# Gated long-convolution attention block followed by a routed mixture-of-experts feed-forward block

A Trainium2 kernel in raw Bass, and a series of changes to it. Each change is traced through the code, then its result is given.

The kernel first runs four groups of four batch entries: ScalarE and VectorE normalise rows, TensorE and VectorE form the convolution attention, and the router picks six of 32 experts per token while Pool scatters token rows into per-expert lists in DRAM. In the same groups a shared expert writes its result to SHOUT_AT in work, and the sync block stores it to sums[0], raising shared_free after each store. Then 128 tiles of 128 list rows pass through a pipeline over work: load_tile fetches a row slot, TensorE does xT, gate_up, hT and down, VectorE applies the routing weight in times, and copy_y places the result for add_tile. Pool adds each result by an indirect accumulating DMA into sums[0] or sums[1] by tile parity. The engines run from separate blocks, and counted semaphores such as t_wstep, t_h, t_y_copied and t_added order every reuse of a buffer.

## The inputs

The reference program's inputs, by name, type and shape:

~~~text
x: float32 [16, 128, 256]
ctx_2048: float32 [16, 128, 256]
g_xattn: float32 [1]
g_ffn: float32 [1]
L0_xattn_ssm_kernel: float32 [16, 256]
L0_xattn_D: float32 [16]
L0_ffn_w_router: float32 [256, 32]
L0_ffn_corr_bias: float32 [32]
L0_ffn_gate_w: float32 [32, 256, 176]
L0_ffn_up_w: float32 [32, 256, 176]
L0_ffn_down_w: float32 [32, 176, 256]
L0_ffn_sh_gate_w: float32 [256, 352]
L0_ffn_sh_up_w: float32 [256, 352]
L0_ffn_sh_down_w: float32 [352, 256]
~~~

## The kernel

This version passes the check below. Parts that the changes do not touch are left out, as marked.

~~~python
import numpy as np
import concourse.bass as bass
from concourse import mybir
from contextlib import ExitStack
P = 128
B, HD, L = 16, 128, 256
NH, DH = 16, 8
BLK = L // P
GB = 4
NG = B // GB
HALF = NH // 2
NP = DH * (DH + 1) // 2
PAIR_AT = [sum(DH - k for k in range(d)) for d in range(DH)]
E, TOPK = 32, 6
NGRP, TOPG = 8, 4
EPG = E // NGRP
M = 176
MH = M // 2
SHM = 2 * M
T = B * HD
KC = L // P
NT = T * TOPK // P + E
LIST = T
ROW = L + 1 + E
TOK_AT, SCORE_AT = L, L + 1
EARLY = 24
EPS = 1e-5
WGU_E = KC * 2 * M
WD_E = 2 * L
WD_AT = E * WGU_E
ARENA = WD_AT + E * WD_E
CTX_AT = EARLY * WGU_E
TOE_AT = CTX_AT + NG * BLK * HD * GB
PROD_AT = TOE_AT + NH * L
PROD_H = BLK * HALF * NP * GB
CONV_AT = PROD_AT + 2 * PROD_H
CONV_H = HALF * BLK * NP * GB
Z_AT = CONV_AT + 2 * CONV_H
Z_SIZE = HALF * BLK * DH * DH * GB
WIDE_AT = Z_AT + Z_SIZE - 3 * P
assert Z_AT + Z_SIZE <= ARENA
WORK = BLK * 4 * GB * P
X2T_AT, SILU_AT, HS_AT = 0, 1024, 1024 + 2 * SHM
HST_AT = HS_AT + 2 * SHM
SHOUT_AT = HST_AT + 4 * P
assert SHOUT_AT + GB * L <= WORK
NX = 4
XT_AT = NX * ROW
SG_AT = XT_AT + 2 * L
H_AT = SG_AT + 2 * M
HT_AT = H_AT + 2 * M
Y_AT = HT_AT + 2 * L
TW_AT = Y_AT + NX * L
assert TW_AT + NX <= WORK
def build(nc, x, ctx_t, toeplitz, g_xattn, g_ffn, skip_d, w_router, corr_bias,
          w_gu, w_down, sh_gu, sh_down, out):
    fp32, bf16, u32, i32 = mybir.dt.float32, mybir.dt.bfloat16, mybir.dt.uint32, mybir.dt.int32
    ALU = mybir.AluOpType
    ACT = mybir.ActivationFunctionType
    AX = mybir.AxisListType.X
    lists = nc.dram_tensor("expert_lists", ((E + 1) * LIST, ROW), fp32, kind="Internal").ap()
    sums = [nc.dram_tensor(f"token_sums{i}", (T + P, L), fp32, kind="Internal").ap() for i in range(2)]
    ctx = ExitStack()
    with ctx:
        def sb(name, shape, dt=fp32):
            return ctx.enter_context(nc.sbuf_tensor(name, shape, dt))
        def sem(name):
            return ctx.enter_context(nc.semaphore(name))
        arena = sb("arena", [P, ARENA])
        work = sb("work", [P, WORK])
        rows = sb("rows", [P, B, L])
        shgu_sb = sb("shgu_sb", [P, KC, 2 * SHM])
# ... lines 73 to 86 left out
        lane = lane_dump[:, 0:1]
        dump = lane_dump[:, 1:2]
        tok_id = sb("tok_id", [P, B])
        iota_e = sb("iota_e", [P, E])
        list_at = sb("list_at", [P, E])
        tile_at = sb("tile_at", [P, T // P])
        earlier = sb("earlier", [P, NGRP, NGRP])
        slots = sb("slots", [P, GB, DH], u32)
        stats = sb("stats", [P, GB, 6])
        moments = sb("moments", [P, GB, 2])
        newton = sb("newton", [P, 3, GB])
        norm = sb("norm", [P, 2, GB])
        tile_row = sb("tile_row", [P, NT], i32)
        tile_exp = sb("tile_exp", [P, NT], i32)
        tile_dump = sb("tile_dump", [P, NT])
        dest = sb("dest", [P, NX], u32)
        bank = [ctx.enter_context(nc.psum_tensor(f"bank{i}", [P, 512], fp32)) for i in range(8)]
        def win(t, at, dims, parts=P):
            return bass.AP(t, at, [[int(np.prod(t.shape[1:])), parts]] + [list(d) for d in dims])
        ctx_v = win(arena, CTX_AT, [[BLK * HD * GB, NG], [HD * GB, BLK], [DH * GB, NH], [1, DH * GB]])
        toe_v = win(arena, TOE_AT, [[L, NH], [1, L]])
        wgu_v = win(arena, 0, [[1, E * WGU_E]])
        wd_v = win(arena, WD_AT, [[1, E * WD_E]], parts=MH)
        inputs_in = sem("inputs_in")
        consts_done = sem("consts_done")
        iota_done = sem("iota_done")
        toe_done = sem("toe_done")
        tanh_done = sem("tanh_done")
        blank_done = sem("blank_done")
        blanks_stored = sem("blanks_stored")
        vstep = sem("vector_steps")
        ln1_done, xn_ready, qT_ready, q_ready = sem("ln1_done"), sem("xn_ready"), sem("qT_ready"), sem("q_ready")
        products_ready, conv_ready, conv_copied = sem("products_ready"), sem("conv_ready"), sem("conv_copied")
        pairs_summed, attn_ready, ln2_done = sem("pairs_summed"), sem("attn_ready"), sem("ln2_done")
        x2_ready, x2T_ready, x2T_copied = sem("x2_ready"), sem("x2T_ready"), sem("x2T_copied")
        logits_ready, scores_ready = sem("logits_ready"), sem("scores_ready")
        mask_ready, rank_ready, slots_ready = sem("mask_ready"), sem("rank_ready"), sem("slots_ready")
        scattered, payload_free, shared_free = sem("scattered"), sem("payload_free"), sem("shared_free")
        gate_ready, silu_ready, sh_h_ready = sem("gate_ready"), sem("silu_ready"), sem("sh_h_ready")
        sh_hT_ready, sh_hT_copied = sem("sh_hT_ready"), sem("sh_hT_copied")
        sh_ready, sh_copied, sh_stored = sem("sh_ready"), sem("sh_copied"), sem("sh_stored")
        counts_ready, meta_ready, meta_spread, tables_ready = (
            sem("counts_ready"), sem("meta_ready"), sem("meta_spread"), sem("tables_ready"))
        early_in, late_in = sem("early_weights_in"), sem("late_weights_in")
        t_loaded = [sem(f"tile_loaded{i}") for i in range(NX)]
        t_xT, t_xT_copied, t_gu, t_silu, t_h = sem("t_xT"), sem("t_xT_copied"), sem("t_gu"), sem("t_silu"), sem("t_h")
        t_hT, t_hT_copied, t_y, t_y_copied = sem("t_hT"), sem("t_hT_copied"), sem("t_y"), sem("t_y_copied")
        t_wstep = sem("t_weight_steps")
        t_added = [sem(f"tile_added{i}") for i in range(2)]
        sums_in = [sem(f"sums_in{i}") for i in range(NG)]
        f_added, f_done = sem("final_added"), sem("final_done")
        out_stored = sem("out_stored")
        ctx.enter_context(nc.allow_low_precision(reason="small whole numbers, exact in bfloat16"))
        held = sem("held")
        block = ctx.enter_context(nc.Block())
        def added(t, u):
            return (t // 2 + 1) * 16 if isinstance(t, int) else (t - u % 2) * 8 + 16
        INPUTS = 16 * 11
        V = 59
        @block.sync
        def _(sp):
            sp.dma_start(rows[:, :, :], x.rearrange("b p l -> p b l")).then_inc(inputs_in, 16)
            sp.dma_start(win(arena, CTX_AT, [[BLK * HD * GB, NG], [1, BLK * HD * GB]]),
                         ctx_t.rearrange("g p n -> p g n")).then_inc(inputs_in, 16)
            sp.dma_start(toe_v, toeplitz).then_inc(inputs_in, 16)
            sp.dma_start(gates[:, 0:1], g_xattn.partition_broadcast(P)).then_inc(inputs_in, 16)
            sp.dma_start(gates[:, 1:2], g_ffn.partition_broadcast(P)).then_inc(inputs_in, 16)
            sp.dma_start(skip_sb[:, :], skip_d.partition_broadcast(P)).then_inc(inputs_in, 16)
            sp.dma_start(bias_sb[:, :], corr_bias.partition_broadcast(P)).then_inc(inputs_in, 16)
            sp.dma_start(router_sb[:, :, :], w_router.rearrange("(c p) e -> p c e", p=P)).then_inc(inputs_in, 16)
            sp.dma_start(shgu_sb[:, :, 0:SHM], sh_gu[0].rearrange("(c p) m -> p c m", p=P)).then_inc(inputs_in, 16)
            sp.dma_start(shgu_sb[:, :, SHM:2 * SHM], sh_gu[1].rearrange("(c p) m -> p c m", p=P)).then_inc(inputs_in, 16)
            sp.dma_start(shd_sb[:, :, :], sh_down.rearrange("(c p) n -> p c n", p=MH)).then_inc(inputs_in, 16)
            sp.wait_ge(blank_done, 1)
            sp.dma_start(bass.AP(lists.tensor, 0, [[ROW, P], [LIST * ROW, E + 1], [1, ROW]]),
                         win(blank, 0, [[0, E + 1], [1, ROW]])).then_inc(blanks_stored, 16)
            sp.dma_start(sums[1].rearrange("(n p) c -> p n c", p=P),
                         win(blank, 0, [[0, T // P + 1], [1, L]])).then_inc(blanks_stored, 16)
            sp.dma_start(sums[0][T:T + P, :], blank[:, 0:L]).then_inc(blanks_stored, 16)
            sp.dma_start(win(arena, 0, [[1, EARLY * WGU_E]]), w_gu[:, 0:EARLY * WGU_E]).then_inc(early_in, 16)
            sp.sem_inc(shared_free, 1)
            with sp.Fori(0, NG) as g:
                sp.wait_ge(sh_copied, g * GB + GB)
                sp.dma_start(sums[0].rearrange("(n p) c -> p n c", p=P)[:, bass.ds(g * GB, GB), :],
                             win(work, SHOUT_AT, [[L, GB], [1, L]])).then_inc(sh_stored, 16)
                sp.wait_ge(sh_stored, g * 16 + 16)
                sp.sem_inc(shared_free, 1)
            sp.wait_ge(pairs_summed, 2 * NG)
            sp.dma_start(win(arena, EARLY * WGU_E, [[1, (E - EARLY) * WGU_E]]),
                         w_gu[:, EARLY * WGU_E:E * WGU_E]).then_inc(late_in, 16)
            sp.wait_ge(tables_ready, 1)
            sp.dma_start(wd_v, w_down).then_inc(late_in, 16)
            sp.wait_ge(t_added[0], 16 * (NT // 2))
            sp.wait_ge(t_added[1], 16 * (NT // 2))
            for c in range(NG):
                for i in range(2):
                    sp.dma_start(win(arena, (2 * c + i) * GB * L, [[L, GB], [1, L]]),
                                 sums[i].rearrange("(n p) c -> p n c", p=P)[:, c * GB:(c + 1) * GB, :]
                                 ).then_inc(sums_in[c], 16)
            for c in range(NG):
# ... lines 187 to 191 left out
        def _(pool):
            step = [0]
            def link(ins):
                step[0] += 1
                ins.then_inc(iota_done, 1)
                pool.wait_ge(iota_done, step[0])
            iota_i = win(work, 0, [[1, 1 + E]]).bitcast(i32)
            nc.gpsimd.memset(ident[:, :], 0.0)
            nc.gpsimd.memset(before_b[:, :], 0.0)
# ... lines 201 to 212 left out
            link(nc.gpsimd.tensor_copy(iota_e[:, :], iota_i[:, 1:33]))
            nc.gpsimd.tensor_scalar(dump[:, :], lane[:, :], float(T), None, ALU.add)
            nc.gpsimd.tensor_scalar(list_at[:, :], iota_e[:, :], float(LIST), None, ALU.mult)
            link(nc.gpsimd.tensor_scalar(tile_at[:, :], iota_e[:, 0:T // P], float(P), None, ALU.mult))
            link(nc.gpsimd.tensor_scalar(tok_id[:, :], tile_at[:, :], lane[:, 0:1], None, ALU.add))
            nc.gpsimd.memset(blank[:, :], 0.0).then_inc(consts_done, 1)
            pool.wait_ge(consts_done, 1)
            nc.gpsimd.tensor_copy(blank[:, TOK_AT:TOK_AT + 1], dump[:, :]).then_inc(blank_done, 1)
            pool.wait_ge(blanks_stored, 48)
            pool.sem_inc(payload_free, 1)
            with pool.Fori(0, NG) as g:
                pool.wait_ge(slots_ready, g + 1)
                pool.sem_inc(held, 1)
                for b in range(GB):
                    for k in range(TOPK):
                        nc.gpsimd.indirect_dma_start(
                            lists, bass.IndirectOffsetOnAxis(ap=slots[:, b, k:k + 1], axis=0),
                            payload[:, b, :], None).then_inc(scattered, 16)
                pool.wait_ge(scattered, (g + 1) * (GB * TOPK * 16))
                pool.sem_inc(payload_free, 1)
            def add_tile(t, u):
                pool.wait_ge(t_y_copied, t + 1)
                pool.wait_ge(t_wstep, t + 1)
                if not (isinstance(t, int) and t < 2):
                    pool.wait_ge(t_added[u % 2], added(t - 2, u))
                pool.sem_inc(held, 1)
                nc.gpsimd.indirect_dma_start(
                    sums[u % 2], bass.IndirectOffsetOnAxis(ap=dest[:, u:u + 1], axis=0),
                    win(work, Y_AT + u * L, [[1, L]]), None,
                    compute_op=ALU.add).then_inc(t_added[u % 2], 16)
            pool.wait_ge(sh_stored, 16 * NG)
            for t in range(4):
                add_tile(t, t % 4)
            with pool.Fori(1, NT // 4) as n:
                for u in range(4):
                    add_tile(n * 4 + u, u)
        @block.scalar
        def _(act):
            act.wait_ge(inputs_in, INPUTS)
            nc.scalar.activation(gates[:, :], gates[:, :], ACT.Tanh).then_inc(tanh_done, 1)
            with act.Fori(0, NG) as g:
                act.wait_ge(ln1_done, g + 1)
                act.sem_inc(held, 1)
                for b in range(GB):
                    last = nc.scalar.activation(win(work, b * L, [[1, L]]), rows[:, bass.ds(g * GB + b, 1), :],
                                                ACT.Identity, bias=norm[:, 1, b:b + 1], scale=norm[:, 0, b:b + 1])
                last.then_inc(xn_ready, 1)
                for p in range(2):
                    act.wait_ge(qT_ready, g * 2 + p + 1)
                    for b in range(2):
                        last = nc.scalar.copy(
                            win(q_sb, 2 * p + b, [[DH * GB, BLK], [BLK * DH * GB, NH], [GB, DH]]),
                            win(bank[p], b * L, [[P, BLK], [DH, NH], [1, DH]]))
                last.then_inc(q_ready, 1)
                for h in range(NH):
                    act.wait_ge(conv_ready, g * NH + h + 1)
                    nc.scalar.copy(win(arena, CONV_AT + h * BLK * NP * GB, [[1, BLK * NP * GB]]),
                                   bank[2 + h % 2][:, 0:BLK * NP * GB]).then_inc(conv_copied, 1)
                act.wait_ge(ln2_done, g + 1)
                act.wait_ge(payload_free, g + 1)
                act.sem_inc(held, 1)
                for b in range(GB):
                    last = nc.scalar.activation(payload[:, b, 0:L], rows[:, bass.ds(g * GB + b, 1), :],
                                                ACT.Identity, bias=norm[:, 1, b:b + 1], scale=norm[:, 0, b:b + 1])
                last.then_inc(x2_ready, 1)
                for p in range(2):
                    act.wait_ge(x2T_ready, g * 2 + p + 1)
                    nc.scalar.copy(win(work, X2T_AT + p * 512, [[1, 512]]), bank[p][:, :]).then_inc(x2T_copied, 1)
                act.wait_ge(logits_ready, g + 1)
                nc.scalar.activation(payload[:, :, SCORE_AT:ROW], win(bank[4], 0, [[E, GB], [1, E]]),
                                     ACT.Sigmoid).then_inc(scores_ready, 1)
                def shared_silu(b):
                    act.wait_ge(gate_ready, g * GB + b + 1)
                    nc.scalar.activation(win(work, SILU_AT + b % 2 * SHM, [[1, SHM]]), bank[5][:, 0:SHM],
                                         ACT.Silu).then_inc(silu_ready, 1)
                for b in range(GB):
                    shared_silu(b)
                    act.wait_ge(sh_hT_ready, g * GB + b + 1)
                    nc.scalar.copy(win(work, HST_AT, [[1, 512]], parts=MH), bank[7][0:MH, :]).then_inc(sh_hT_copied, 1)
                    act.wait_ge(sh_ready, g * GB + b + 1)
                    nc.scalar.copy(win(work, SHOUT_AT + b * L, [[1, L]]), bank[2 + b % 2][:, 0:L]).then_inc(sh_copied, 1)
            act.wait_ge(tables_ready, 1)
            act.wait_ge(payload_free, NG + 1)
            act.wait_ge(sh_stored, 16 * NG)
            def load_tile(t, u):
                first = act.value_load(tile_row[0:1, bass.ds(t, 1)], min_val=0, max_val=E * LIST)
                if not (isinstance(t, int) and t < NX):
                    act.wait_ge(t_wstep, t - NX + 1)
                    act.wait_ge(t_xT, t - NX + 1)
                act.dma_start(win(work, u * ROW, [[1, ROW]]), lists[bass.ds(first, P), :]).then_inc(t_loaded[u], 16)
            def copy_xT(t, u):
                act.wait_ge(t_xT, t + 1)
                nc.scalar.copy(win(work, XT_AT + u % 2 * L, [[1, L]]), bank[u % 2][:, 0:L]).then_inc(t_xT_copied, 1)
            def silu(t, u):
                act.wait_ge(t_gu, t + 1)
                nc.scalar.activation(win(work, SG_AT + u % 2 * M, [[1, M]]), bank[2 + u % 2][:, 0:M],
                                     ACT.Silu).then_inc(t_silu, 1)
            def copy_y(t, u):
                act.wait_ge(t_y, t + 1)
                if not (isinstance(t, int) and t < NX):
                    act.wait_ge(t_added[u % 2], added(t - NX, u))
                nc.scalar.copy(win(work, Y_AT + u * L, [[1, L]]), bank[6 + u % 2][:, 0:L]).then_inc(t_y_copied, 1)
            def tile_step(t, u, lo=0, hi=NT):
                if not isinstance(t, int) or t + 1 < NT:
                    copy_xT(t + 1, (u + 1) % 4)
                if not isinstance(t, int) or t + 3 < NT and t >= 1:
                    load_tile(t + 3, (u + 3) % 4)
                if not isinstance(t, int) or t < NT:
                    silu(t, u)
                if not isinstance(t, int) or t >= 2:
                    copy_y(t - 2, (u + 2) % 4)
            for t in range(4):
                load_tile(t, t)
            copy_xT(0, 0)
            for t in range(4):
                tile_step(t, t)
            with act.Fori(1, NT // 4 - 1) as n:
                for u in range(4):
                    tile_step(n * 4 + u, u)
# ... lines 332 to 334 left out
        def _(dve):
            count = [0]
            dve.wait_ge(inputs_in, INPUTS)
            dve.wait_ge(iota_done, 5)
            nc.vector.tensor_tensor(win(arena, Z_AT, [[P, NH], [1, P]]), win(ident, 0, [[0, NH], [1, P]]),
                                    win(skip_sb, 0, [[1, NH], [0, P]]), ALU.mult).then_inc(toe_done, 1)
            dve.wait_ge(toe_done, 1)
            toe_diag = win(arena, TOE_AT, [[L, NH], [1, P]])
            nc.vector.tensor_tensor(toe_diag, toe_diag, win(arena, Z_AT, [[P, NH], [1, P]]), ALU.add).then_inc(toe_done, 1)
            dve.wait_ge(tanh_done, 1)
            with dve.Fori(0, NG) as g:
                count[0] = 0
                def link(ins, hold=False):
                    count[0] += 1
                    ins.then_inc(vstep, 1)
                    dve.wait_ge(vstep, g * V + count[0])
                    if hold:
                        dve.sem_inc(held, 1)
                def layernorm(done):
                    for b in range(GB):
                        last = nc.vector.bn_stats(stats[:, b, :], rows[:, bass.ds(g * GB + b, 1), :].rearrange("p a l -> p (a l)"))
                    link(last, hold=True)
                    for b in range(GB):
                        last = nc.vector.bn_aggr(moments[:, b, :], stats[:, b, :])
                    link(last)
                    v, y, z = newton[:, 0, :], newton[:, 1, :], newton[:, 2, :]
                    link(nc.vector.tensor_scalar(v, moments[:, :, 1], EPS, None, ALU.add))
                    link(nc.vector.tensor_scalar(y.bitcast(i32), v.bitcast(i32), -0.5, float(0x5F3759DF),
                                                 ALU.mult, ALU.add))
                    for n in range(4):
                        link(nc.vector.tensor_tensor(z, y, y, ALU.mult))
                        link(nc.vector.scalar_tensor_tensor(z, z, -0.5, v, ALU.mult, ALU.mult))
                        r = norm[:, 0, :] if n == 3 else y
                        link(nc.vector.scalar_tensor_tensor(r, z, 1.5, y, ALU.add, ALU.mult))
                    nc.vector.scalar_tensor_tensor(norm[:, 1, :], moments[:, :, 0], -1.0, norm[:, 0, :],
                                                   ALU.mult, ALU.mult).then_inc(done, 1)
                layernorm(ln1_done)
                for s in range(2):
                    for d in range(DH):
                        n = (DH - d) * GB
                        c = ctx_v[:, bass.ds(g, 1), :, s * HALF:(s + 1) * HALF, :].rearrange("p a k h n -> p (a k) h n")
                        last = nc.vector.tensor_tensor(
                            win(arena, PROD_AT + s * PROD_H + PAIR_AT[d] * GB,
                                [[HALF * NP * GB, BLK], [NP * GB, HALF], [1, n]]),
                            c[:, :, :, 0:n], c[:, :, :, d * GB:d * GB + n], ALU.mult)
                    last.then_inc(products_ready, 1)
                dve.wait_ge(q_ready, g + 1)
                HB = HALF * BLK
                for s in range(2):
                    dve.wait_ge(conv_copied, g * NH + (s + 1) * HALF)
                    for d in range(DH):
                        y = win(arena, CONV_AT + s * CONV_H + PAIR_AT[d] * GB, [[NP * GB, HB], [GB, DH - d], [1, GB]])
                        for i0, z0 in ((0, d * GB), (d, d * DH * GB)) if d else ((0, 0),):
                            last = nc.vector.tensor_tensor(
                                win(arena, Z_AT + z0, [[DH * DH * GB, HB], [(DH + 1) * GB, DH - d], [1, GB]]),
                                y, win(q_sb, s * HB * DH * GB + i0 * GB, [[DH * GB, HB], [GB, DH - d], [1, GB]]),
                                ALU.mult)
                    link(last)
                    if s == 0:
                        dve.wait_ge(shared_free, g + 1)
                    ZH = DH * DH * GB
                    for k in range(BLK):
                        for i in range(4):
                            z = [win(arena, Z_AT + k * ZH + ii * DH * GB, [[BLK * ZH, HALF], [GB, DH], [1, GB]])
                                 for ii in (i, i + 4)]
                            last = nc.vector.tensor_tensor(
                                win(work, (k * 4 + i) * GB * P + s * HALF * DH, [[DH, HALF], [1, DH], [P, GB]]),
                                z[0], z[1], ALU.add)
                    last.then_inc(pairs_summed, 1)
                    dve.wait_ge(pairs_summed, g * 2 + s + 1)
                for p in range(2):
                    dve.wait_ge(attn_ready, g * 2 + p + 1)
                    r = rows[:, bass.ds(g * GB + 2 * p, 2), :].rearrange("p b l -> p (b l)")
                    last = nc.vector.scalar_tensor_tensor(r, bank[p][:, :], gates[:, 0:1], r, ALU.mult, ALU.add)
                link(last, hold=True)
                layernorm(ln2_done)
                dve.wait_ge(scores_ready, g + 1)
                nc.vector.tensor_copy(payload[:, :, TOK_AT], tok_id[:, bass.ds(g * GB, GB)])
                at = [Z_AT]
                def tmp(*shape):
                    n = int(np.prod(shape))
                    o = at[0]
                    at[0] += n
                    return o
                def flat(o, n, step=1):
                    return win(arena, o, [[step, n]])
                scores = payload[:, :, SCORE_AT:ROW]
                sfc = tmp(GB, E)
# ... lines 423 to 468 left out
                for b in range(GB):
                    ins = nc.vector.tensor_tensor(seen_b[:, b + 1, :], seen_b[:, b, :], mask_b[:, b, :], ALU.add)
                    link(ins) if b + 1 < GB else ins.then_inc(mask_ready, 1)
                dve.wait_ge(mask_ready, g + 1)
                dve.wait_ge(rank_ready, g + 1)
                nc.vector.tensor_copy(seen_b[:, 0, :], seen_b[:, GB, :])
                place = tmp(GB, E)
# ... lines 476 to 483 left out
                for b in range(GB):
                    dve.wait_ge(silu_ready, g * GB + b + 1)
                    nc.vector.tensor_tensor(win(work, HS_AT + b % 2 * SHM, [[1, SHM]]),
                                            win(work, SILU_AT + b % 2 * SHM, [[1, SHM]]), bank[6][:, 0:SHM],
# ... lines 488 to 490 left out
            def chain(ins):
                base[0] += 1
                ins.then_inc(vstep, 1)
                dve.wait_ge(vstep, base[0])
            at = [Z_AT]
            def tmp(n):
                at[0] += n
                return at[0] - n
            def flat(o, n=1):
                return win(arena, o, [[1, n]])
            cnt, cmp, nt = tmp(E), tmp(E * (T // P)), tmp(E)
            PAD = E // 2
            run = [tmp(PAD + E), tmp(PAD + E)]
            nc.vector.memset(flat(run[0], PAD), 0.0)
            nc.vector.memset(flat(run[1], PAD), 0.0)
            dve.wait_ge(counts_ready, 1)
            chain(nc.vector.tensor_copy(flat(cnt, E), bank[4][:, 0:E]))
            chain(nc.vector.tensor_tensor(win(arena, cmp, [[T // P, E], [1, T // P]]), win(arena, cnt, [[1, E], [0, T // P]]),
# ... lines 509 to 516 left out
            past, pn, ex, first, n_e, c1 = tmp(E), tmp(E), tmp(1), tmp(1), tmp(1), tmp(1)
            chain(nc.vector.tensor_scalar(flat(past, E), flat(run[src] + PAD, E), lane[:, 0:1], None, ALU.is_le))
            chain(nc.vector.tensor_tensor(flat(pn, E), flat(past, E), flat(nt, E), ALU.mult))
            nc.vector.tensor_reduce(flat(ex), flat(past, E), AX, ALU.add)
            chain(nc.vector.tensor_reduce(flat(first), flat(pn, E), AX, ALU.add))
            chain(nc.vector.tensor_scalar(flat(past, E), iota_e[:, :], flat(ex), None, ALU.is_equal))
            chain(nc.vector.tensor_tensor(flat(pn, E), flat(past, E), flat(cnt, E), ALU.mult))
            chain(nc.vector.tensor_reduce(flat(n_e), flat(pn, E), AX, ALU.add))
# ... lines 525 to 528 left out
            chain(nc.vector.scalar_tensor_tensor(flat(meta), flat(ex), float(LIST), flat(start), ALU.mult, ALU.add))
            chain(nc.vector.tensor_scalar(flat(meta + 1), flat(ex), float(E - 1), None, ALU.min))
            chain(nc.vector.tensor_tensor(flat(meta + 2), flat(off), flat(start), ALU.subtract))
            assert at[0] <= WIDE_AT
            nc.vector.tensor_copy(win(arena, WIDE_AT, [[P, 3], [1, P]]), win(arena, meta, [[1, 3], [0, P]])).then_inc(meta_ready, 1)
            dve.wait_ge(meta_spread, 1)
            nc.vector.tensor_copy(tile_row[:, :], bank[5][:, 0:P])
            nc.vector.tensor_copy(tile_exp[:, :], bank[5][:, P:2 * P])
            nc.vector.tensor_scalar(tile_dump[:, :], bank[5][:, 2 * P:3 * P], lane[:, 0:1], dump[:, 0:1],
                                    ALU.is_gt, ALU.mult).then_inc(tables_ready, 1)
            dve.wait_ge(tables_ready, 1)
            def times(t, u):
                e = dve.value_load(tile_exp[0:1, bass.ds(t, 1)], min_val=0, max_val=E - 1)
                dve.wait_ge(t_loaded[u], (t // 4 + 1) * 16 if isinstance(t, int) else (t - u) * 4 + 16)
                x_at = u * ROW
                w = win(work, TW_AT + u, [[1, 1]])
                nc.vector.tensor_copy(w, win(work, x_at + SCORE_AT, [[1, E]])[:, bass.ds(e, 1)])
                if not (isinstance(t, int) and t < NX):
                    dve.wait_ge(t_added[u % 2], added(t - NX, u))
                nc.vector.tensor_tensor(dest[:, u:u + 1], win(work, x_at + TOK_AT, [[1, 1]]),
                                        tile_dump[:, bass.ds(t, 1)], ALU.max).then_inc(t_wstep, 1)
                dve.wait_ge(t_wstep, t + 1)
                dve.wait_ge(t_silu, t + 1)
                nc.vector.scalar_tensor_tensor(win(work, H_AT + u % 2 * M, [[1, M]]), win(work, SG_AT + u % 2 * M, [[1, M]]),
                                               w, bank[2 + u % 2][:, M:2 * M], ALU.mult, ALU.mult).then_inc(t_h, 1)
            def copy_hT(t, u):
                dve.wait_ge(t_hT, t + 1)
                nc.vector.tensor_copy(win(work, HT_AT + u % 2 * L, [[1, L]], parts=MH),
                                      bank[4 + u % 2][0:MH, 0:L]).then_inc(t_hT_copied, 1)
            def tile_step(t, u):
                if not isinstance(t, int) or t < NT:
                    times(t, u)
                if not isinstance(t, int) or 1 <= t <= NT:
                    copy_hT(t - 1, (u + 3) % 4)
            for t in range(4):
                tile_step(t, t)
            with dve.Fori(1, NT // 4 - 1) as n:
                for u in range(4):
                    tile_step(n * 4 + u, u)
            for t in range(NT - 4, NT + 1):
                tile_step(t, t % 4)
            for c in range(NG):
                a = win(arena, 2 * c * GB * L, [[1, GB * L]])
                b = win(arena, (2 * c + 1) * GB * L, [[1, GB * L]])
                dve.wait_ge(sums_in[c], 32)
                nc.vector.tensor_tensor(a, a, b, ALU.add).then_inc(f_added, 1)
                dve.wait_ge(f_added, c + 1)
                nc.vector.scalar_tensor_tensor(a, a, gates[:, 1:2],
                                               rows[:, c * GB:(c + 1) * GB, :].rearrange("p b l -> p (b l)"),
                                               ALU.mult, ALU.add).then_inc(f_done, 1)
        @block.tensor
        def _(pe):
# ... lines 581 to 586 left out
            CB = NP * GB
# ... lines 588 to 629 left out
                def shared_up(b):
                    if b:
                        pe.wait_ge(sh_h_ready, g * GB + b)
                    for half in range(2):
                        for k in range(KC):
                            last = nc.tensor.matmul(bank[5 + half][:, 0:SHM], x2T(b, k),
                                                    shgu_sb[:, k, half * SHM:(half + 1) * SHM],
                                                    start=(k == 0), stop=(k == KC - 1))
                    last.then_inc(gate_ready, 1)
# ... lines 639 to 667 left out
            def xT(t, u):
                pe.wait_ge(t_loaded[u], (t // 4 + 1) * 16 if isinstance(t, int) else (t - u) * 4 + 16)
                if not (isinstance(t, int) and t < 2):
                    pe.wait_ge(t_xT_copied, t - 1)
                for k in range(KC):
                    last = nc.tensor.transpose(bank[u % 2][:, k * P:(k + 1) * P],
                                               win(work, u * ROW + k * P, [[1, P]]), ident[:, :])
                last.then_inc(t_xT, 1)
            def gate_up(t, u, e):
                pe.wait_ge(t_xT_copied, t + 1)
                if not (isinstance(t, int) and t < 2):
                    pe.wait_ge(t_h, t - 1)
                for k in range(KC):
                    last = nc.tensor.matmul(bank[2 + u % 2][:, 0:2 * M], win(work, XT_AT + u % 2 * L + k * P, [[1, P]]),
                                            wgu_v[:, bass.ds(e * WGU_E + k * 2 * M, 2 * M)],
                                            start=(k == 0), stop=(k == KC - 1))
                last.then_inc(t_gu, 1)
            def hT(t, u):
                pe.wait_ge(t_h, t + 1)
                if not (isinstance(t, int) and t < 2):
                    pe.wait_ge(t_hT_copied, t - 1)
                for c in range(2):
                    last = nc.tensor.transpose(bank[4 + u % 2][0:MH, c * P:(c + 1) * P],
                                               win(work, H_AT + u % 2 * M + c * MH, [[1, MH]]), ident[:, :])
                last.then_inc(t_hT, 1)
            def down(t, u, e):
                pe.wait_ge(t_hT_copied, t + 1)
                if not (isinstance(t, int) and t < 2):
                    pe.wait_ge(t_y_copied, t - 1)
                for c in range(2):
                    last = nc.tensor.matmul(bank[6 + u % 2][:, 0:L], win(work, HT_AT + u % 2 * L + c * P, [[1, P]], parts=MH),
                                            wd_v[:, bass.ds(e * WD_E + c * L, L)],
                                            start=(c == 0), stop=(c == 1))
                last.then_inc(t_y, 1)
            def expert(t):
                return pe.value_load(tile_exp[0:1, bass.ds(t, 1)], min_val=0, max_val=E - 1)
            def tile_step(t, u):
                if not isinstance(t, int) or t + 1 < NT:
                    xT(t + 1, (u + 1) % 4)
                if not isinstance(t, int) or t < NT:
                    gate_up(t, u, expert(t))
                if not isinstance(t, int) or 1 <= t <= NT:
                    hT(t - 1, (u + 3) % 4)
                if not isinstance(t, int) or t >= 2:
                    down(t - 2, (u + 2) % 4, expert(t - 2))
# ... lines 713 to 720 left out
def toeplitz_layout(kern):
    kern = np.asarray(kern)
    padded = np.concatenate([np.zeros((NH, P), kern.dtype), kern], axis=1)
    at = P + np.arange(L)[None, :] - np.arange(P)[:, None]
    return np.ascontiguousarray(padded[:, at].transpose(1, 0, 2)).reshape(P, NH * L)
def kernel(x, ctx_2048, g_xattn, g_ffn, L0_xattn_ssm_kernel, L0_xattn_D, L0_ffn_w_router,
# ... lines 727 to 747 left out
    args = [nc.dram_tensor(n, a.shape, mybir.dt.from_np(a.dtype), kind="ExternalInput").ap()
            for n, a in arrays.items()]
    out = nc.dram_tensor("out", (B, HD, L), mybir.dt.float32, kind="ExternalOutput").ap()
# ... lines 751 to 753 left out
~~~

## The check

Each version is built for the chip and then run in the instruction-level simulator with its race detector on. The run must end, and the outputs must be finite and agree with the reference within bounds. A version can fail by a data race (a PSUM bank conflict among them), a semaphore race, a deadlock, NaN or inf, wrong values, a read of memory that it has not written, or a refusal by the build. The simulator fills memory that was never written with NaN and refuses most reads of bytes that still belong to an earlier tile.

## Change 1, to the kernel above

~~~diff
--- before.py
+++ after.py
@@ -50,8 +50,8 @@
 H_AT = SG_AT + 2 * M
 HT_AT = H_AT + 2 * M
 Y_AT = HT_AT + 2 * L
-TW_AT = Y_AT + NX * L
-assert TW_AT + NX <= WORK
+TW_AT = Y_AT + 2 * L
+assert TW_AT + 2 <= WORK
 def build(nc, x, ctx_t, toeplitz, g_xattn, g_ffn, skip_d, w_router, corr_bias,
           w_gu, w_down, sh_gu, sh_down, out):
     fp32, bf16, u32, i32 = mybir.dt.float32, mybir.dt.bfloat16, mybir.dt.uint32, mybir.dt.int32
~~~

The change places TW_AT two L-wide slots after Y_AT instead of NX slots, and the assert now counts two weight words instead of NX. Two things are to be checked: whether every slot that copy_y writes and add_tile reads at Y_AT + u * L lies clear of the words at TW_AT, and whether each word w that times writes at TW_AT + u keeps its value until its scalar_tensor_tensor reads it.

`Y_AT + u * L` with `u` from 0 to 3 gives `copy_y` four slots of 256 columns, starting 0, 256, 512 and 768 columns after `Y_AT`. `TW_AT` is now `Y_AT + 512`, and `times` still forms `w` from `TW_AT + u`, four words at 512 to 515. Slot 2 therefore has all four weight words as its first columns; the assert checks only the end of `work`.

`times(4, 0)` writes word 0, waits for `t_silu` at 5, then reads `w` in `scalar_tensor_tensor`. On ScalarE `silu(4, 0)` raises that count, and `copy_y(2, 2)` follows and writes over word 0. It waits for `t_y` at 3 and for `t_added[0]` at `added(-2, 2)`, which is 0. `down` for tile 2 raises `t_y` after `hT` for tile 3 has seen `t_h` at 4 and after `t_hT_copied` has reached 3; both counts come from VectorE work ahead of `times(4, 0)`. No wait separates the write of `work` from the read of `w`, so they race, and a result element can stand in for the weight.

Verdict: it fails with a data race.

Result: the version failed with a data race.

~~~text
RaceCondition: Single-core race (core 0)
WRITE(work) without proper synchronization with prior op READ(work) which is DVE instruction #656, but this WRITE is only synchronized with DVE instructions through #653.
Prior Instruction I-1508 : DVE TensorScalarPtr wait:S[t_silu]>=R[DVE_tmp_1504] out=[dt.float32@work_set+2020:[[4096, 128], [1, 176]]] in=[dt.float32@work_set+1668:[[4096, 128], [1, 176]], dt.float32@work_set+3396:[[4096, 128], [1, 1]], dt.float32@bank2_set+176:[[512, 128], [1, 176]]] op0=AluOpType.mult reverse0=False op1=AluOpType.mult reverse1=False apply_transpose=False is_tensor_scalar_addr=False is_scalar_tensor_tensor=True is_tensor_tensor_scan=False negate_second_output=False  update:S[t_h]++1
[cut]
~~~

## Change 2, to the kernel above

~~~diff
--- before.py
+++ after.py
@@ -309,9 +309,9 @@
                                      ACT.Silu).then_inc(t_silu, 1)
             def copy_y(t, u):
                 act.wait_ge(t_y, t + 1)
-                if not (isinstance(t, int) and t < NX):
-                    act.wait_ge(t_added[u % 2], added(t - NX, u))
-                nc.scalar.copy(win(work, Y_AT + u * L, [[1, L]]), bank[6 + u % 2][:, 0:L]).then_inc(t_y_copied, 1)
+                if not (isinstance(t, int) and t < 2):
+                    act.wait_ge(t_added[u % 2], t // 2 * 16 if isinstance(t, int) else (t - u % 2) * 8)
+                nc.scalar.copy(win(work, Y_AT + u % 2 * L, [[1, L]]), bank[6 + u % 2][:, 0:L]).then_inc(t_y_copied, 1)
             def tile_step(t, u, lo=0, hi=NT):
                 if not isinstance(t, int) or t + 1 < NT:
                     copy_xT(t + 1, (u + 1) % 4)
~~~

The change makes copy_y write its result at Y_AT + u % 2 * L and rewrites the t_added count for which it waits. Two things are to be checked: whether the new t_added count covers the last add that read the slot copy_y overwrites, and whether add_tile for tile t reads the slot that copy_y wrote for tile t.

Each add raises its parity's `t_added` by 16. The new count is `t // 2 * 16`, or `(t - u % 2) * 8` in the loop: 16 at tile 2, 32 at tiles 4 and 5. That is every earlier tile of the same parity, so the add of tile t - 2 has finished before `copy_y` writes for tile t. That add needs `copy_y` and `times` only up to tile t - 2, so the wait ends. This place holds.

`add_tile` still reads `win(work, Y_AT + u * L, [[1, L]])`. For tile 2, `copy_y(2, 2)` writes at `Y_AT`, while `add_tile(2, 2)` reads at `Y_AT + 512`; for tile 3 the pair is `Y_AT + 256` and `Y_AT + 768`. `SHOUT_AT` is 2944 and `Y_AT` is 2884, so the columns read are `SHOUT_AT + 452` to `SHOUT_AT + 963`, where the last group's shared-expert copies left finite numbers. `pool.wait_ge(sh_stored, 16 * NG)` orders the read after those copies, so there is no race. Of the 128 tiles, 64 add these leftovers to the rows that `dest` names and lose their own results, so the sums are finite and wrong.

Verdict: it gives wrong values.

Result: the version gave wrong values.

~~~text
output 0 (16, 128, 256): relative error 7.129e-01 (under 2e-2 is asked for); farthest at (10, 22, 39): -110.5582275390625 for 41.71604919433594
~~~

## Change 3, to the kernel above

~~~diff
--- before.py
+++ after.py
@@ -50,8 +50,8 @@
 H_AT = SG_AT + 2 * M
 HT_AT = H_AT + 2 * M
 Y_AT = HT_AT + 2 * L
-TW_AT = Y_AT + NX * L
-assert TW_AT + NX <= WORK
+TW_AT = Y_AT + 2 * L
+assert TW_AT + 2 <= WORK
 def build(nc, x, ctx_t, toeplitz, g_xattn, g_ffn, skip_d, w_router, corr_bias,
           w_gu, w_down, sh_gu, sh_down, out):
     fp32, bf16, u32, i32 = mybir.dt.float32, mybir.dt.bfloat16, mybir.dt.uint32, mybir.dt.int32
@@ -309,9 +309,9 @@
                                      ACT.Silu).then_inc(t_silu, 1)
             def copy_y(t, u):
                 act.wait_ge(t_y, t + 1)
-                if not (isinstance(t, int) and t < NX):
-                    act.wait_ge(t_added[u % 2], added(t - NX, u))
-                nc.scalar.copy(win(work, Y_AT + u * L, [[1, L]]), bank[6 + u % 2][:, 0:L]).then_inc(t_y_copied, 1)
+                if not (isinstance(t, int) and t < 2):
+                    act.wait_ge(t_added[u % 2], t // 2 * 16 if isinstance(t, int) else (t - u % 2) * 8)
+                nc.scalar.copy(win(work, Y_AT + u % 2 * L, [[1, L]]), bank[6 + u % 2][:, 0:L]).then_inc(t_y_copied, 1)
             def tile_step(t, u, lo=0, hi=NT):
                 if not isinstance(t, int) or t + 1 < NT:
                     copy_xT(t + 1, (u + 1) % 4)
~~~

The change lays out two result slots and two weight words in work, and makes copy_y write slot u % 2 after a rewritten t_added wait. Two things are to be checked: whether the addresses that add_tile and times form from u agree with the new layout at Y_AT and TW_AT, and whether copy_y's t_added count covers the add that last read its slot.

`add_tile` keeps `win(work, Y_AT + u * L, [[1, L]])`, so `add_tile(2, 2)` reads `Y_AT + 512` to `Y_AT + 767`. `times` keeps `w = win(work, TW_AT + u, [[1, 1]])`, and `TW_AT` is now `Y_AT + 512`: the four words are the first four columns of that read. `add_tile(2, 2)` waits for `t_y_copied` at 3, `t_wstep` at 3 and `t_added[0]` at 16. The count `t_y_copied` 3 follows `down` for tile 2, hence `copy_hT` for tile 2 in VectorE's step 3. `times(4, 0)` comes after that step and writes word 0 in its first `tensor_copy`, behind only `t_loaded[0]` at 32; its `t_added` wait stands below that line. Nothing orders the add's read of `work` and this write, so they race.

The count in `copy_y`, 16 for each earlier tile of its parity, does cover the add of tile t - 2. A second fault remains: tile 2's result is in slot 0, and its add takes slot 2. Values are compared after the run has ended, so the race stops the version first.

Verdict: it fails with a data race.

Result: the version failed with a data race.

~~~text
RaceCondition: Single-core race (core 0)
READ(work) without proper synchronization with prior op WRITE(work) which is DVE instruction #654, but this READ is only synchronized with DVE instructions through #653. The current op is SDMA packets on SWDGE queue 0 (qPoolDynamic) engines 0,1,2,3,4,5,6,7,8,9,10,11,12,13,14,15 (#98 on engine 0).
Prior Instruction I-1481 : DVE TensorCopy out=[dt.float32@work_set+3396:[[4096, 128], [1, 1]]] in=[dt.float32@work_set:R[DVE_tmp_1486][[4096, 128], [1, 1]]] 
Current Instruction I-255 :  PL DMACopy out=[dt.float32@token_sums0_set:[[256, 2176], [1, 256]]] in=[dt.float32@work_set+3396:[[4096, 128], [1, 256]], dt.uint32@dest_set+2:[[4, 128], [1, 1]], R[Pool_last_index_253]] queue=qPoolDynamic mode=Copy oob_is_err=True cce_op=AluOpType.add single_packet=False ant_dge_precooked=False  update:S[tile_added0]+=16
~~~

## Change 4, to the kernel above

~~~diff
--- before.py
+++ after.py
@@ -50,8 +50,8 @@
 H_AT = SG_AT + 2 * M
 HT_AT = H_AT + 2 * M
 Y_AT = HT_AT + 2 * L
-TW_AT = Y_AT + NX * L
-assert TW_AT + NX <= WORK
+TW_AT = Y_AT + 2 * L
+assert TW_AT + 2 <= WORK
 def build(nc, x, ctx_t, toeplitz, g_xattn, g_ffn, skip_d, w_router, corr_bias,
           w_gu, w_down, sh_gu, sh_down, out):
     fp32, bf16, u32, i32 = mybir.dt.float32, mybir.dt.bfloat16, mybir.dt.uint32, mybir.dt.int32
@@ -99,7 +99,7 @@
         tile_row = sb("tile_row", [P, NT], i32)
         tile_exp = sb("tile_exp", [P, NT], i32)
         tile_dump = sb("tile_dump", [P, NT])
-        dest = sb("dest", [P, NX], u32)
+        dest = sb("dest", [P, 2], u32)
         bank = [ctx.enter_context(nc.psum_tensor(f"bank{i}", [P, 512], fp32)) for i in range(8)]
         def win(t, at, dims, parts=P):
             return bass.AP(t, at, [[int(np.prod(t.shape[1:])), parts]] + [list(d) for d in dims])
@@ -131,6 +131,7 @@
         t_loaded = [sem(f"tile_loaded{i}") for i in range(NX)]
         t_xT, t_xT_copied, t_gu, t_silu, t_h = sem("t_xT"), sem("t_xT_copied"), sem("t_gu"), sem("t_silu"), sem("t_h")
         t_hT, t_hT_copied, t_y, t_y_copied = sem("t_hT"), sem("t_hT_copied"), sem("t_y"), sem("t_y_copied")
+        t_rows_read = sem("t_rows_read")
         t_wstep = sem("t_weight_steps")
         t_added = [sem(f"tile_added{i}") for i in range(2)]
         sums_in = [sem(f"sums_in{i}") for i in range(NG)]
@@ -139,8 +140,6 @@
         ctx.enter_context(nc.allow_low_precision(reason="small whole numbers, exact in bfloat16"))
         held = sem("held")
         block = ctx.enter_context(nc.Block())
-        def added(t, u):
-            return (t // 2 + 1) * 16 if isinstance(t, int) else (t - u % 2) * 8 + 16
         INPUTS = 16 * 11
         V = 59
         @block.sync
@@ -234,11 +233,11 @@
                 pool.wait_ge(t_y_copied, t + 1)
                 pool.wait_ge(t_wstep, t + 1)
                 if not (isinstance(t, int) and t < 2):
-                    pool.wait_ge(t_added[u % 2], added(t - 2, u))
+                    pool.wait_ge(t_added[u % 2], t // 2 * 16 if isinstance(t, int) else (t - u % 2) * 8)
                 pool.sem_inc(held, 1)
                 nc.gpsimd.indirect_dma_start(
-                    sums[u % 2], bass.IndirectOffsetOnAxis(ap=dest[:, u:u + 1], axis=0),
-                    win(work, Y_AT + u * L, [[1, L]]), None,
+                    sums[u % 2], bass.IndirectOffsetOnAxis(ap=dest[:, u % 2:u % 2 + 1], axis=0),
+                    win(work, Y_AT + (u % 2) * L, [[1, L]]), None,
                     compute_op=ALU.add).then_inc(t_added[u % 2], 16)
             pool.wait_ge(sh_stored, 16 * NG)
             for t in range(4):
@@ -309,9 +308,9 @@
                                      ACT.Silu).then_inc(t_silu, 1)
             def copy_y(t, u):
                 act.wait_ge(t_y, t + 1)
-                if not (isinstance(t, int) and t < NX):
-                    act.wait_ge(t_added[u % 2], added(t - NX, u))
-                nc.scalar.copy(win(work, Y_AT + u * L, [[1, L]]), bank[6 + u % 2][:, 0:L]).then_inc(t_y_copied, 1)
+                if not (isinstance(t, int) and t < 2):
+                    act.wait_ge(t_added[u % 2], t // 2 * 16 if isinstance(t, int) else (t - u % 2) * 8)
+                nc.scalar.copy(win(work, Y_AT + u % 2 * L, [[1, L]]), bank[6 + u % 2][:, 0:L]).then_inc(t_y_copied, 1)
             def tile_step(t, u, lo=0, hi=NT):
                 if not isinstance(t, int) or t + 1 < NT:
                     copy_xT(t + 1, (u + 1) % 4)
@@ -541,11 +540,11 @@
                 e = dve.value_load(tile_exp[0:1, bass.ds(t, 1)], min_val=0, max_val=E - 1)
                 dve.wait_ge(t_loaded[u], (t // 4 + 1) * 16 if isinstance(t, int) else (t - u) * 4 + 16)
                 x_at = u * ROW
-                w = win(work, TW_AT + u, [[1, 1]])
+                w = win(work, TW_AT + u % 2, [[1, 1]])
                 nc.vector.tensor_copy(w, win(work, x_at + SCORE_AT, [[1, E]])[:, bass.ds(e, 1)])
-                if not (isinstance(t, int) and t < NX):
-                    dve.wait_ge(t_added[u % 2], added(t - NX, u))
-                nc.vector.tensor_tensor(dest[:, u:u + 1], win(work, x_at + TOK_AT, [[1, 1]]),
+                if not (isinstance(t, int) and t < 2):
+                    dve.wait_ge(t_added[u % 2], t // 2 * 16 if isinstance(t, int) else (t - u % 2) * 8)
+                nc.vector.tensor_tensor(dest[:, u % 2:u % 2 + 1], win(work, x_at + TOK_AT, [[1, 1]]),
                                         tile_dump[:, bass.ds(t, 1)], ALU.max).then_inc(t_wstep, 1)
                 dve.wait_ge(t_wstep, t + 1)
                 dve.wait_ge(t_silu, t + 1)
~~~

The change reduces the result slots, weight words and dest columns to two, indexes them by u % 2, writes the t_added counts out in place of added, and declares t_rows_read. Two things are to be checked: whether the add for which times waits on t_added can finish without a later step of times, and whether w at TW_AT + u % 2 is read by its scalar_tensor_tensor before times overwrites it.

`times` for tile t waits for 16 per earlier tile of its parity, so for its parity's adds through that of tile t - 2, the last add to read `dest` column `u % 2`. That add needs `t_wstep` and `t_y_copied` at t - 1. The copy needs `down` for t - 2, which needs `copy_hT` for t - 2; VectorE does that in step t - 1, after `times` for t - 1. Ahead of `down`, `gate_up` for t and `hT` for t - 1 ask `t_h` for t - 1 and t. Ahead of `copy_y`, `load_tile` for t + 3 asks `t_wstep` for t. All of these counts come from VectorE steps before t, so the wait ends.

Word `TW_AT + u % 2` is next written by `times` for t + 2. Before it, `copy_hT` for t waits for `t_hT` at t + 1, and `hT` for t waits for `t_h` at t + 1, which the `scalar_tensor_tensor` raises after reading `w`. The overwrite follows the read. The two slots end at `Y_AT + 511`, just below `TW_AT`; `copy_y` and `add_tile` both use slot `u % 2`, and `copy_y` waits for add t - 2 before reusing it.

Verdict: it passes the check.

Result: the version passed the check.

## Change 5, on top of change 4

~~~diff
--- before.py
+++ after.py
@@ -284,6 +284,8 @@
                     act.wait_ge(gate_ready, g * GB + b + 1)
                     nc.scalar.activation(win(work, SILU_AT + b % 2 * SHM, [[1, SHM]]), bank[5][:, 0:SHM],
                                          ACT.Silu).then_inc(silu_ready, 1)
+                act.wait_ge(shared_free, g + 1)
+                act.sem_inc(held, 1)
                 for b in range(GB):
                     shared_silu(b)
                     act.wait_ge(sh_hT_ready, g * GB + b + 1)
@@ -296,7 +298,7 @@
             def load_tile(t, u):
                 first = act.value_load(tile_row[0:1, bass.ds(t, 1)], min_val=0, max_val=E * LIST)
                 if not (isinstance(t, int) and t < NX):
-                    act.wait_ge(t_wstep, t - NX + 1)
+                    act.wait_ge(t_rows_read, t - NX + 1)
                     act.wait_ge(t_xT, t - NX + 1)
                 act.dma_start(win(work, u * ROW, [[1, ROW]]), lists[bass.ds(first, P), :]).then_inc(t_loaded[u], 16)
             def copy_xT(t, u):
@@ -389,8 +391,6 @@
                                 y, win(q_sb, s * HB * DH * GB + i0 * GB, [[DH * GB, HB], [GB, DH - d], [1, GB]]),
                                 ALU.mult)
                     link(last)
-                    if s == 0:
-                        dve.wait_ge(shared_free, g + 1)
                     ZH = DH * DH * GB
                     for k in range(BLK):
                         for i in range(4):
~~~

The change moves the shared_free wait from the vector block's pair sums to the scalar block before shared_silu, and makes load_tile wait on t_rows_read instead of t_wstep. Two things are to be checked: whether t_rows_read reaches the count that load_tile awaits for each reused row slot, and whether the pair sums written to work stay ordered after the store that reads SHOUT_AT.

`tile_step(1, 1)` on ScalarE calls `load_tile(4, 0)`, which now waits for `t_rows_read` at 1. The version it starts from brought that semaphore in with a declaration alone, and this diff adds a wait and no increment. The count stays 0, so ScalarE would park there with `silu` for tile 1 behind it. That point lies after all four groups.

Group 0's shared results fill 1024 columns from `SHOUT_AT`, and the sync block stores them once `sh_copied` is 4. In group 1 the pair sums write four pieces of 64 columns, `P` apart, from `(k * 4 + i) * GB * P + s * HALF * DH`. For `k` 1, `i` 1, `s` 0 the fourth piece begins at 23 * 128, which equals `SHOUT_AT`. VectorE gets there on `q_ready` at 2, `conv_copied` at 24 and its own `link`; none of these follows the store's `sh_stored`. The moved wait stands after ScalarE's `ln2_done` wait, hence after that group's pair sums. The write of `work` can meet the store's read, a race met in group 1, before the parked load.

Verdict: it fails with a data race.

Result: the version failed with a data race.

~~~text
RaceCondition: Single-core race (core 0)
WRITE(work) without proper synchronization with prior op READ(work) that updates sh_stored to 16, but this WRITE only waited on sh_stored >= 0. The prior op is SDMA packets on HWDGE queue of SP (qSPDynamicHW) engines 0,1,2,3,4,5,6,7,8,9,10,11,12,13,14,15 (#15 on engine 0).
Prior Instruction I-83 :  SP DMACopy out=[dt.float32@token_sums0_set:R[SP_tmp_81][[256, 128], [32768, 4], [1, 256]], R64[SP_bcreg1_lo:SP_bcreg1_hi]] in=[dt.float32@work_set+2944:[[4096, 128], [256, 4], [1, 256]], R64[SP_bcreg1_lo:SP_bcreg1_hi]] queue=qSPDynamicHW mode=Copy oob_is_err=True cce_op=AluOpType.bypass single_packet=False ant_dge_precooked=True  update:S[sh_stored]+=16
[cut]
~~~

## Change 6, to the kernel above

~~~diff
--- before.py
+++ after.py
@@ -234,11 +234,11 @@
                 pool.wait_ge(t_y_copied, t + 1)
                 pool.wait_ge(t_wstep, t + 1)
                 if not (isinstance(t, int) and t < 2):
-                    pool.wait_ge(t_added[u % 2], added(t - 2, u))
+                    pool.wait_ge(t_added[u % 2], t // 2 * 16 if isinstance(t, int) else (t - u % 2) * 8)
                 pool.sem_inc(held, 1)
                 nc.gpsimd.indirect_dma_start(
-                    sums[u % 2], bass.IndirectOffsetOnAxis(ap=dest[:, u:u + 1], axis=0),
-                    win(work, Y_AT + u * L, [[1, L]]), None,
+                    sums[u % 2], bass.IndirectOffsetOnAxis(ap=dest[:, u % 2:u % 2 + 1], axis=0),
+                    win(work, Y_AT + (u % 2) * L, [[1, L]]), None,
                     compute_op=ALU.add).then_inc(t_added[u % 2], 16)
             pool.wait_ge(sh_stored, 16 * NG)
             for t in range(4):
~~~

The change makes add_tile take its row numbers from dest column u % 2 and its data from Y_AT + (u % 2) * L, and writes its t_added count out in place of added. Two things are to be checked: whether the written-out count equals added(t - 2, u) for integer and loop tiles, and whether times and copy_y place tile t's row numbers and result where add_tile reads them.

For integer tiles `added(t - 2, u)` is `((t - 2) // 2 + 1) * 16`, which is `t // 2 * 16`. In the loop it is `(t - 2 - u % 2) * 8 + 16`, which is `(t - u % 2) * 8`. Both forms equal the written-out counts, so this place holds.

`times` writes row numbers to `dest[:, u:u + 1]` and `copy_y` writes to `Y_AT + u * L`, four of each, while `add_tile` now reads two. `add_tile(2, 2)` reads `dest` column 0. Its waits, `t_y_copied` at 3, `t_wstep` at 3 and `t_added[0]` at 16, reach back to `copy_hT` for tile 2 in VectorE's step 3. `times(4, 0)` then writes `dest` column 0 after waiting for `t_added[0]` at `added(0, 0)`, which is 16: the add of tile 0 alone. Tile 2's add would bring the count to 32, and `times(4, 0)` does not await that. The write of `dest` and the add's read are unordered, a data race.

Tile 2's add would also take tile 0's rows and result. That wrong sum shows only in the comparison after the run, so the race is met first.

Verdict: it fails with a data race.

Result: the version failed with a data race.

~~~text
RaceCondition: Single-core race (core 0)
READ(dest) without proper synchronization with prior op WRITE(dest) which is DVE instruction #655, but this READ is only synchronized with DVE instructions through #653.
Prior Instruction I-1495 : DVE TensorTensor out=[dt.uint32@dest_set:[[4, 128], [1, 1]]] in=[dt.float32@work_set+256:[[4096, 128], [1, 1]], dt.float32@tile_dump_set:R[DVE_tmp_1496][[128, 128], [1, 1]]] op=AluOpType.max  update:S[t_weight_steps]++1
Current Instruction I-255 :  PL DMACopy out=[dt.float32@token_sums0_set:[[256, 2176], [1, 256]]] in=[dt.float32@work_set+2884:[[4096, 128], [1, 256]], dt.uint32@dest_set:[[4, 128], [1, 1]], R[Pool_last_index_253]] queue=qPoolDynamic mode=Copy oob_is_err=True cce_op=AluOpType.add single_packet=False ant_dge_precooked=False  update:S[tile_added0]+=16
~~~
